# A change to a kernel

A Trainium2 kernel in Tile. Each change is traced through the code before it is run; then its result is given, and at the end why.

## The inputs

From the reference program:

~~~python
kernel_name = 'mk_gnn_preln_d1_gnn_r8_ce48a6'
_drawn_inputs = setup_inputs
def setup_inputs(seed: int=0):
    np.random.seed(seed)
    _w = jnp.asarray
    def _rec_inputs():
        import jax
        import jax.numpy as jnp
        _gk = jax.random.key(seed)
        x = -0.000202 + 1 * jax.random.normal(jax.random.fold_in(_gk, 1), (12500, 128), jnp.float32)
        src = jax.random.randint(jax.random.fold_in(_gk, 2), (400000,), 0, 12500, jnp.int32)
        dst = jax.random.randint(jax.random.fold_in(_gk, 3), (400000,), 0, 12500, jnp.int32)
        _o = jnp.argsort(dst, stable=True)
        src = src[_o]
        dst = dst[_o]
        edge_attr_32 = 0.000196303 + 1.00016 * jax.random.normal(jax.random.fold_in(_gk, 11), (400000, 32), jnp.float32)
        return (x, src, dst, edge_attr_32)
    x, src, dst, edge_attr_32 = _rec_inputs()
    def _L0_gnn_setup():
        import jax, jax.numpy as jnp
        import numpy as np
        N, E = (6250, 100000)
        ND, ED, OD = (128, 32, 128)
        key = jax.random.key(seed)
        ks = jax.random.split(key, 12)
        inp = {'x': jax.random.normal(ks[0], (N, ND), dtype=jnp.float32), 'ei': jax.random.randint(ks[1], (2, E), 0, N, dtype=jnp.int64), 'ea': jax.random.normal(ks[2], (E, ED), dtype=jnp.float32), 'w1': jax.random.normal(ks[3], (2 * ND + ED, OD), dtype=jnp.float32) / np.sqrt(2 * ND + ED), 'b1': jnp.zeros((OD,), dtype=jnp.float32), 'w2': jax.random.normal(ks[4], (OD, OD), dtype=jnp.float32) / np.sqrt(OD), 'b2': jnp.zeros((OD,), dtype=jnp.float32), 'w_ih': jax.random.normal(ks[5], (OD, 3 * ND), dtype=jnp.float32) / np.sqrt(OD), 'b_ih': jnp.zeros((3 * ND,), dtype=jnp.float32), 'w_hh': jax.random.normal(ks[6], (ND, 3 * ND), dtype=jnp.float32) / np.sqrt(ND), 'b_hh': jnp.zeros((3 * ND,), dtype=jnp.float32)}
        return inp
    _L0_gnn_all = _L0_gnn_setup()
    _L0_gnn_in = {k: v for k, v in _L0_gnn_all.items() if k in ('w1', 'b1', 'w2', 'b2', 'w_ih', 'b_ih', 'w_hh', 'b_hh')}
    del _L0_gnn_all
    return {'x': x, 'src': src, 'dst': dst, 'edge_attr_32': edge_attr_32, 'L0_gnn_w1': _L0_gnn_in['w1'], 'L0_gnn_b1': _L0_gnn_in['b1'], 'L0_gnn_w2': _L0_gnn_in['w2'], 'L0_gnn_b2': _L0_gnn_in['b2'], 'L0_gnn_w_ih': _L0_gnn_in['w_ih'], 'L0_gnn_b_ih': _L0_gnn_in['b_ih'], 'L0_gnn_w_hh': _L0_gnn_in['w_hh'], 'L0_gnn_b_hh': _L0_gnn_in['b_hh']}
def setup_inputs(seed=0):
    import zlib
    import numpy as np
    out = dict(_drawn_inputs(seed))
    spreads = {'L0_gnn_b1': (0.0, 0.1),
     'L0_gnn_b2': (0.0, 0.1),
     'L0_gnn_b_ih': (0.0, 0.766),
     'L0_gnn_b_hh': (0.0, 0.8)}
    factors = {}
    for name, (base, spread) in spreads.items():
        noise = np.random.default_rng([zlib.crc32(name.encode()), seed]).standard_normal(out[name].shape)
        drawn = base * np.exp(spread * noise) if base else spread * noise
        out[name] = jnp.asarray(drawn.astype(out[name].dtype))
    for name, factor in factors.items():
        out[name] = (out[name] * factor).astype(out[name].dtype)
    return out
~~~

## The kernel

This version passes the check below.

~~~python
from contextlib import ExitStack
import concourse.bass as bass
import concourse.tile as tile
from concourse import mybir
from concourse._compat import with_exitstack
from concourse.masks import make_identity
F32 = mybir.dt.float32
F16 = mybir.dt.float16
I32 = mybir.dt.int32
I16 = mybir.dt.int16
ET = mybir.EngineType
AF = mybir.ActivationFunctionType
ALU = mybir.AluOpType
AX = mybir.AxisListType
N, E, D, DE = 12500, 400000, 128, 32
T = E // 128
SUP = 20
GRP = 4
GPS = SUP // GRP
SUP0 = T % SUP
NS = T // SUP + 1
W = 128 - DE
LAST = N - W
NT = -(-N // 128)
NFULL = N // 128
BAT = (4,) + (8,) * 11 + (NFULL - 92, 1)
RAW = 16
GBUFS = 18
EARLY = 9
PLACE = 8
STEP = 32
SPREAD = {"act": 24, "dve": 17}
NR = 12672
@with_exitstack
def tile_gnn(ctx: ExitStack, tc: tile.TileContext, x, src, srcT, dstT, eaT, w1, b1, w2T, b2,
             wih, bih, whh, bhh, out):
    nc = tc.nc
    ctx.enter_context(tc.manual_schedule())
    const = ctx.enter_context(tc.tile_pool(name="const", bufs=1))
    gp = ctx.enter_context(tc.tile_pool(name="gp", bufs=GBUFS))
    p2 = ctx.enter_context(tc.tile_pool(name="p2", bufs=2))
    p4 = ctx.enter_context(tc.tile_pool(name="p4", bufs=4))
    p3i = ctx.enter_context(tc.tile_pool(name="p3i", bufs=3))
    early = ExitStack()
    ge = early.enter_context(tc.tile_pool(name="ge", bufs=EARLY, side="right"))
    ps2 = ctx.enter_context(tc.tile_pool(name="ps2", bufs=2, space=bass.MemoryType.PSUM))
    ps1 = ctx.enter_context(tc.tile_pool(name="ps1", bufs=1, space=bass.MemoryType.PSUM))
    dram = ctx.enter_context(tc.tile_pool(name="dram", bufs=1, space=bass.MemoryType.DRAM))
    groups = []
    def tiles(k):
        return (0 if k == 0 else SUP0 + (k - 1) * SUP, SUP0 + k * SUP)
    for k in range(NS):
        t, end = tiles(k)
        while t < end:
            n = min(GRP, end - t)
            groups.append((k, t, n))
            t += n
    NG = len(groups)
    first = {}
    last = {}
    for g, (k, t, n) in enumerate(groups):
        first.setdefault(k, g)
        last[k] = g
    JOBS0 = 2 * EARLY + GBUFS
    mode, order = {}, {}
    for m, n in SPREAD.items():
        order[m] = []
    lo = JOBS0 + 30
    slots = sorted(((i + 0.5) / n, m) for m, n in SPREAD.items() for i in range(n))
    for i, (_, m) in enumerate(slots):
        g = lo + int((i + 0.5) * (NG - 4 - lo) / len(slots))
        mode[g] = m
        order[m].append(g)
    CH = PLACE * SUP
    src_i = {}
    def indices(c):
        if c * CH < T:
            n = min(CH, T - c * CH)
            src_i[c] = p3i.tile([128, CH], I32, name="src_i")
            nc.sync.dma_start(src_i[c][:, :n], srcT[:, c * CH:c * CH + n])
    indices(0)
    NPL = -(-NS // PLACE)
    dst_i = {}
    def dst_tile(c):
        if c >= NPL:
            return
        t0, t1 = tiles(c * PLACE)[0], tiles(min(NS, (c + 1) * PLACE) - 1)[1]
        dst_i[c] = p3i.tile([128, PLACE * SUP], I32, name="dst_i", bufs=2)
        nc.sync.dma_start(dst_i[c][:, :t1 - t0], dstT[:, t0:t1])
    ident = const.tile([128, 128], F32, name="ident")
    make_identity(nc, ident)
    iota = const.tile([128, W], F16, name="iota")
    nc.gpsimd.iota(iota, pattern=[[1, W]], base=0, channel_multiplier=0,
                   allow_small_or_imprecise_dtypes=True)
    A = dram.tile([N, D], F32, name="A")
    stats = [dram.tile([NT * 128, 1], F32, name=f"stats{i}") for i in range(2)]
    S = dram.tile([NR, D + 1], F32, name="S")
    G = {}
    def early_group(g):
        return g < EARLY or EARLY + GBUFS <= g < 2 * EARLY + GBUFS
    taker, rings = {}, {True: [], False: []}
    for g in range(NG):
        if g not in mode:
            ring = rings[early_group(g)]
            size = EARLY if early_group(g) else GBUFS
            taker[g] = ring[-size] if len(ring) >= size else -1
            ring.append(g)
    def gather(g):
        if g >= NG:
            return
        if g in mode:
            return
        k, t0, n = groups[g]
        pool = ge if early_group(g) else gp
        G[g] = pool.tile([128, GRP, D], F32, name="G")
        table = x if g < RAW else A
        for j in range(n):
            c, i = divmod(t0 + j, CH)
            nc.gpsimd.indirect_dma_start(
                out=G[g][:, j, :], out_offset=None, in_=table,
                in_offset=bass.IndirectOffsetOnAxis(ap=src_i[c][:, i:i + 1], axis=0))
    for g in range(RAW):
        gather(g)
    w1a = const.tile([128, D], F32, name="w1a")
    nc.scalar.dma_start(w1a, w1[0:128, :])
    eps = const.tile([128, 1], F32, name="eps")
    nc.vector.memset(eps, 1e-5)
    zero = const.tile([128, 1], F32, name="zero")
    nc.vector.memset(zero, 0.0)
    ones = const.tile([1, 128], F32, name="ones")
    nc.vector.memset(ones, 1.0)
    brow = const.tile([33, 512], F32, name="brow")
    nc.vector.memset(brow, 0.0)
    TOT = [const.tile([128, 2 * W], F32, name=f"TOT{i}") for i in range(2)]
    DEG = [const.tile([33, 2 * W], F32, name=f"DEG{i}") for i in range(2)]
    for i in range(2):
        nc.vector.memset(TOT[i], 0.0)
        nc.vector.memset(DEG[i], 0.0)
        nc.vector.memset(DEG[i][32:33, :W], 1.0)
    def bn(pool, xs, P, n):
        b = pool.tile([128, SUP, 6], F32, name="bn")
        mv = pool.tile([128, SUP, 2], F32, name="mv")
        for j in range(n):
            nc.vector.bn_stats(b[:P, j, :], xs(j))
        for j in range(n):
            nc.vector.bn_aggr(mv[:P, j, :], b[:P, j, :])
        return mv
    def bn_sqrt(pool, mv, P, n):
        s = pool.tile([128, SUP], F32, name="s")
        nc.scalar.activation(s[:P, :n], mv[:P, :n, 1], AF.Sqrt, bias=eps[:P, :])
        return mv, s
    def bn_fin(pool, st, mvs, P, n):
        mv, s = mvs
        y = pool.tile([128, SUP], F32, name="y")
        nc.vector.reciprocal(y[:P, :n], s[:P, :n])
        v = pool.tile([128, SUP], F32, name="v")
        nc.vector.tensor_scalar(v[:P, :n], mv[:P, :n, 1], 1e-5, -0.5, op0=ALU.add, op1=ALU.mult)
        nc.vector.tensor_tensor(v[:P, :n], v[:P, :n], y[:P, :n], op=ALU.mult)
        nc.vector.tensor_tensor(v[:P, :n], v[:P, :n], y[:P, :n], op=ALU.mult)
        nc.vector.scalar_tensor_tensor(st[:P, :n, 0], v[:P, :n], 1.5, y[:P, :n],
                                       op0=ALU.add, op1=ALU.mult)
        nc.vector.scalar_tensor_tensor(st[:P, :n, 1], mv[:P, :n, 0], -1.0, st[:P, :n, 0],
                                       op0=ALU.mult, op1=ALU.mult)
    def relu_norm(o, xi, st):
        nc.scalar.activation(o, xi, AF.Relu, bias=st[:, 1:2], scale=st[:, 0:1])
    st_all = const.tile([128, NT, 2], F32, name="st_all")
    nc.vector.memset(st_all[:, NFULL, :], 0.0)
    hT_all = const.tile([128, N], F32, name="hT_all")
    with tc.tile_pool(name="pp", bufs=3) as pp:
        bats = [(sum(BAT[:b]), n) for b, n in enumerate(BAT)]
        xs = {}
        def PB(b):
            return 128 if bats[b][0] < NFULL else N - NFULL * 128
        def nodes(t, i0, n, P):
            return t[i0 * 128:i0 * 128 + n * P, :].rearrange("(i p) f -> p i f", p=P)
        def load(b):
            if b < len(bats):
                i0, n = bats[b]
                P = PB(b)
                xs[b] = pp.tile([128, 8, D], F32, name="xs", bufs=5)
                nc.sync.dma_start(xs[b][:P, :n, :], nodes(x, i0, n, P))
        mvs, asb, todo = {}, {}, []
        def stat(b):
            if b < len(bats):
                i0, n = bats[b]
                mvs[b] = bn(pp, lambda j: xs[b][:PB(b), j, :], PB(b), n)
        def sqr(b):
            if b < len(bats):
                mvs[b] = bn_sqrt(pp, mvs[b], PB(b), bats[b][1])
        def fin(b):
            if b < len(bats):
                i0, n = bats[b]
                bn_fin(pp, st_all[:, i0:i0 + n, :], mvs.pop(b), PB(b), n)
        def evict():
            b, c, pa = todo.pop(0)
            i0, n = bats[b]
            P, e = PB(b), min(n, c + 4)
            nc.scalar.copy(asb[b][:P, c:e, :], pa[:P, :e - c, :])
            if e == n:
                nc.sync.dma_start(nodes(A, i0, n, P), asb[b][:P, :n, :])
        for b in range(4):
            load(b)
        w1b = const.tile([128, D], F32, name="w1b")
        nc.sync.dma_start(w1b, w1[128:256, :])
        wih_s = const.tile([128, 3 * D], F32, name="wih_s")
        nc.sync.dma_start(wih_s, wih)
        whh_s = const.tile([128, 3 * D], F32, name="whh_s")
        nc.sync.dma_start(whh_s, whh)
        w2T_s = const.tile([128, D], F32, name="w2T_s")
        nc.sync.dma_start(w2T_s, w2T)
        b2_s = const.tile([128, 1], F32, name="b2_s")
        nc.sync.dma_start(b2_s, b2.rearrange("(f o) -> f o", o=1))
        rows = const.tile([1, 6 * D + D], F32, name="rows")
        nc.sync.dma_start(rows[:, 0:384], bih.rearrange("(o f) -> o f", o=1))
        nc.sync.dma_start(rows[:, 384:768], bhh.rearrange("(o f) -> o f", o=1))
        nc.sync.dma_start(rows[:, 768:896], b1.rearrange("(o f) -> o f", o=1))
        RW = []
        for i in range(3):
            r = const.tile([128, D], F32, name=f"RW{i}")
            nc.sync.dma_start(r[W:128, :], w1[256:288, :])
            RW.append(r)
        indices(1)
        base_d = const.tile([1, NS - 1], I32, name="base_d")
        nc.sync.dma_start(base_d, dstT[0:1, SUP0::SUP])
        dst_tile(0)
        stat(0)
        sqr(0)
        fin(0)
        stat(1)
        sqr(1)
        chunks = [(b, c) for b, (i0, n) in enumerate(bats) for c in range(0, n, 4)]
        def mm(q):
            b, c = chunks[q]
            i0, n = bats[b]
            P = PB(b)
            pa = ps2.tile([128, GRP, D], F32, name="pre")
            for j in range(c, min(n, c + 4)):
                n0 = (i0 + j) * 128
                nc.tensor.matmul(pa[:P, j - c, :], hT_all[:, n0:n0 + P], w1a,
                                 start=True, stop=True)
            todo.append((b, c, pa))
        for q, (b, c) in enumerate(chunks):
            i0, n = bats[b]
            P, e = PB(b), min(n, c + 4)
            if c == 0:
                asb[b] = pp.tile([128, 8, D], F32, name="asb", bufs=2)
                stat(b + 2)
                fin(b + 1)
                load(b + 4)
            for j in range(c, e):
                relu_norm(xs[b][:P, j, :], xs[b][:P, j, :], st_all[:P, i0 + j, :])
            pt = ps2.tile([128, 512], F32, name="oh")
            for j in range(c, e):
                nc.tensor.transpose(pt[:, (j - c) * P:(j - c + 1) * P], xs[b][:P, j, :],
                                    ident[:P, :P])
            n0 = (i0 + c) * 128
            nc.vector.tensor_copy(hT_all[:, n0:n0 + (e - c) * P], pt[:, :(e - c) * P])
            if todo:
                evict()
            if q:
                mm(q - 1)
            if e == n:
                sqr(b + 2)
        evict()
        mm(len(chunks) - 1)
        evict()
        pt = ps2.tile([128, 512], F32, name="oh")
        stT = pp.tile([NT, 2, 128], F32, name="stT", bufs=1)
        for i in range(2):
            nc.tensor.transpose(pt[:NT, i * 128:(i + 1) * 128], st_all[:, :, i], ident)
        nc.vector.tensor_copy(stT.rearrange("i c p -> i (c p)"), pt[:NT, :256])
        for i in range(2):
            nc.sync.dma_start(stats[i].rearrange("(i p) o -> i (p o)", p=128), stT[:, i, :])
    p3 = ctx.enter_context(tc.tile_pool(name="p3", bufs=3, reuse_waits="tile"))
    base_f = const.tile([1, NS], F32, name="base_f")
    nc.vector.tensor_copy(base_f[:, 1:], base_d)
    nc.vector.memset(base_f[:, 0:1], 0.0)
    nc.vector.tensor_scalar(base_f, base_f, float(LAST), 0.0, op0=ALU.min, op1=ALU.max)
    base_i = const.tile([1, NS], I32, name="base_i")
    nc.vector.tensor_copy(base_i, base_f)
    base_b = const.tile([128, NS], F32, name="base_b")
    pm = ps1.tile([128, 512], F32, name="misc")
    nc.tensor.matmul(pm[:, :NS], ones, base_f, start=True, stop=True)
    nc.vector.tensor_copy(base_b, pm[:, :NS])
    dloc = const.tile([128, T], F16, name="dloc")
    lim = const.tile([128, 2, NPL], F32, name="lim")
    def place(c):
        if c >= NPL:
            return
        k0, k1 = c * PLACE, min(NS, (c + 1) * PLACE)
        t0, t1 = tiles(k0)[0], tiles(k1 - 1)[1]
        df = p2.tile([128, PLACE * SUP], F32, name="dst_f")
        nc.vector.tensor_copy(df[:, :t1 - t0], dst_i.pop(c)[:, :t1 - t0])
        if k0 == 0:
            nc.vector.tensor_copy(dloc[:, :SUP0], df[:, :SUP0])
        kb = max(k0, 1)
        tb = tiles(kb)[0]
        nc.vector.tensor_tensor(
            dloc[:, tb:t1].rearrange("p (k t) -> p k t", t=SUP),
            df[:, tb - t0:t1 - t0].rearrange("p (k t) -> p k t", t=SUP),
            base_b[:, kb:k1, None].to_broadcast([128, k1 - kb, SUP]), op=ALU.subtract)
        nc.vector.tensor_reduce(lim[:, 0, c:c + 1], dloc[:, t0:t1], AX.X, ALU.max)
        nc.vector.tensor_reduce(lim[:, 1, c:c + 1], dloc[:, t0:t1], AX.X, ALU.min)
    place(0)
    b1b = const.tile([128, D], F32, name="b1b")
    pm = ps1.tile([128, 512], F32, name="nd")
    nc.tensor.matmul(pm[:, :D], ones, rows[:, 768:896], start=True, stop=True)
    nc.vector.tensor_copy(b1b, pm[:, :D])
    w2ih = const.tile([128, 3 * D], F32, name="w2ih")
    delta_r = const.tile([1, NS - 1], F32, name="delta_r")
    delta_c = const.tile([1, NS - 1], F32, name="delta_c")
    delta_i = const.tile([1, NS - 1], I32, name="delta_i")
    def node_setup():
        nc.vector.tensor_tensor(delta_r, base_f[:, 1:], base_f[:, :-1], op=ALU.subtract)
        nc.vector.tensor_scalar(delta_c, delta_r, float(W), 0.0, op0=ALU.min, op1=ALU.max)
        nc.vector.tensor_copy(delta_i, delta_c)
        pm = ps1.tile([128, 512], F32, name="nd")
        nc.tensor.matmul(pm[:, :384], w2T_s, wih_s, start=True, stop=True)
        nc.vector.tensor_copy(w2ih, pm[:, :384])
        pm = ps1.tile([128, 512], F32, name="misc")
        nc.tensor.matmul(pm[0:1, :384], b2_s, wih_s, start=True, stop=True)
        nc.vector.tensor_copy(brow[0:1, :384], pm[0:1, :384])
        nc.vector.tensor_tensor(rows[:, 0:256], rows[:, 0:256], rows[:, 384:640], op=ALU.add)
        nc.vector.tensor_copy(brow[32:33, 0:384], rows[:, 0:384])
        nc.vector.tensor_copy(brow[32:33, 384:512], rows[:, 640:768])
    flag = const.tile([1, 1], I32, name="flag")
    def check_windows():
        m = const.tile([128, 2], F32, name="lim1")
        nc.vector.tensor_reduce(m[:, 0:1], lim[:, 0, :], AX.X, ALU.max)
        nc.vector.tensor_reduce(m[:, 1:2], lim[:, 1, :], AX.X, ALU.min)
        bad = const.tile([128, 2], F32, name="bad")
        nc.vector.tensor_scalar(bad[:, 0:1], m[:, 0:1], float(W - 1), None, op0=ALU.is_gt)
        nc.vector.tensor_scalar(bad[:, 1:2], m[:, 1:2], 0.0, None, op0=ALU.is_lt)
        one = const.tile([128, 1], F32, name="one")
        nc.vector.tensor_tensor(one, bad[:, 0:1], bad[:, 1:2], op=ALU.max)
        pm = ps1.tile([128, 512], F32, name="misc")
        nc.tensor.transpose(pm[0:1, :128], one, ident)
        f = const.tile([1, 4], F32, name="flags")
        nc.vector.tensor_reduce(f[:, 0:1], pm[0:1, :128], AX.X, ALU.max)
        nc.vector.tensor_tensor(delta_r, delta_r, delta_c, op=ALU.not_equal)
        nc.vector.tensor_reduce(f[:, 1:2], delta_r, AX.X, ALU.max)
        nc.vector.tensor_scalar(f[:, 2:3], base_f[:, NS - 1:NS], float(LAST), None,
                                op0=ALU.not_equal)
        nc.vector.tensor_reduce(f[:, 3:4], f[:, 0:3], AX.X, ALU.max)
        nc.vector.tensor_copy(flag, f[:, 3:4])
    Ls, xw, sw, hw, hwT, regs, dcol, OH, RT, HE, SEG = ({} for _ in range(11))
    def fetch(k):
        if k >= NS:
            return
        t0, t1 = tiles(k)
        Ls[k] = p3.tile([128, SUP * 128], F32, name="L", bufs=2)
        nc.sync.dma_start(Ls[k][W:128, :(t1 - t0) * 128], eaT[:, t0 * 128:t1 * 128])
    def fetch_window(k):
        if k >= NS:
            return
        b = nc.sync.value_load(base_i[0:1, k:k + 1], min_val=0, max_val=LAST)
        regs[k] = b
        xw[k] = p4.tile([W, D], F32, name="xw")
        nc.sync.dma_start(xw[k], x[bass.ds(b, W), :])
        sw[k] = p4.tile([W, 2], F32, name="sw")
        for i in range(2):
            nc.sync.dma_start(sw[k][:, i:i + 1], stats[i][bass.ds(b, W), :])
        dcol[k] = p4.tile([W, GPS], F32, name="dcol")
    def window(k):
        if k >= NS:
            return
        hw[k] = p4.tile([W, D], F32, name="hw")
        relu_norm(hw[k], xw[k], sw[k])
        yield
        pm = ps1.tile([128, 512], F32, name="misc")
        nc.tensor.transpose(pm[:, :W], hw[k], ident[:W, :W])
        yield
        hwT[k] = p4.tile([128, W], F32, name="hwT")
        nc.scalar.copy(hwT[k], pm[:, :W])
        yield
        pm = ps1.tile([128, 512], F32, name="misc")
        nc.tensor.matmul(pm[:W, :D], hwT[k], w1b, start=True, stop=True)
        yield
        nc.vector.tensor_tensor(RW[k % 3][:W, :], pm[:W, :D], b1b[:W, :], op=ALU.add)
    def onehot(g):
        if g >= NG:
            return
        k, t0, n = groups[g]
        OH[g] = gp.tile([128, GRP, W], F32, name="OH", bufs=7)
        nc.vector.tensor_tensor(
            OH[g][:, :n, :], dloc[:, t0:t0 + n, None].to_broadcast([128, n, W]),
            iota[:, None, :].to_broadcast([128, n, W]), op=ALU.is_equal)
    def raw_h(g):
        if g < RAW:
            for j in range(groups[g][2]):
                relu_norm(G[g][:, j, :], G[g][:, j, :], HE[g][:, j, :])
    def raw_stats(g):
        if g < RAW:
            n = groups[g][2]
            HE[g] = bn_sqrt(p2, bn(p2, lambda j: G[g][:, j, :], 128, n), 128, n)
    def raw_fin(g):
        if g < RAW:
            n = groups[g][2]
            st = p2.tile([128, GRP, 2], F32, name="st_raw", bufs=4)
            bn_fin(p2, st[:, :n, :], HE[g], 128, n)
            HE[g] = st
    PT, PP = {}, {}
    def flip(g):
        if g >= NG:
            return
        k, t0, n = groups[g]
        PT[g] = ps2.tile([128, 512], F32, name="oh")
        for j in range(n):
            nc.tensor.transpose(PT[g][:W, j * 128:(j + 1) * 128], OH[g][:, j, :], ident)
    def unflip(g):
        if g >= NG:
            return
        k, t0, n = groups[g]
        c0 = (t0 - tiles(k)[0]) * 128
        nc.scalar.activation(Ls[k][:W, c0:c0 + n * 128], PT.pop(g)[:W, :n * 128], AF.Copy,
                             accum_out=dcol[k][:, g - first[k]:g - first[k] + 1])
        if g < RAW:
            pt = ps1.tile([128, 512], F32, name="misc")
            for j in range(n):
                nc.tensor.transpose(pt[:, j * 128:(j + 1) * 128], G[g][:, j, :], ident)
            hT = p3.tile([128, 512], F32, name="hTe", bufs=2)
            nc.vector.tensor_copy(hT[:, :n * 128], pt[:, :n * 128])
            HE[g] = hT
    def pre(g):
        if g >= NG:
            return
        k, t0, n = groups[g]
        c0 = (t0 - tiles(k)[0]) * 128
        PP[g] = ps2.tile([128, GRP, D], F32, name="pre")
        for j in range(n):
            nc.tensor.matmul(PP[g][:, j, :], Ls[k][:, c0 + j * 128:c0 + (j + 1) * 128],
                             RW[k % 3], start=True, stop=g not in HE)
            if g in HE:
                nc.tensor.matmul(PP[g][:, j, :], HE[g][:, j * 128:(j + 1) * 128], w1a,
                                 start=False, stop=True)
    def plus(g):
        if g >= NG or g in HE:
            return
        n = groups[g][2]
        X = p3.tile([128, GRP, D], F32, name="X", bufs=2)
        nc.vector.tensor_tensor(X[:, :n, :], PP[g][:, :n, :], G.pop(g)[:, :n, :], op=ALU.add)
        PP[g] = X
    def relu(g):
        if g >= NG:
            return
        n = groups[g][2]
        RT[g] = p3.tile([128, GRP, D], F32, name="R", bufs=3)
        nc.scalar.activation(RT[g][:, :n, :], PP.pop(g)[:, :n, :], AF.Relu)
        G.pop(g, None)
        HE.pop(g, None)
    def seg(g):
        k, t0, n = groups[g]
        if g == first[k]:
            SEG[k] = ps2.tile([128, 512], F32, name="seg")
        for j in range(n):
            nc.tensor.matmul(SEG[k][:, :W], RT[g][:, j, :], OH[g][:, j, :],
                             start=(g == first[k] and j == 0), stop=(g == last[k] and j == n - 1))
        RT.pop(g)
        OH.pop(g)
    def carry(k, pm):
        cur, prv = TOT[k % 2], TOT[(k + 1) % 2]
        dcur, dprv = DEG[k % 2], DEG[(k + 1) % 2]
        if k == 0:
            nc.vector.tensor_copy(cur[:, :W], SEG[k][:, :W])
            nc.vector.tensor_copy(dcur[0:1, :W], pm[0:1, :W])
        else:
            d = nc.vector.value_load(delta_i[0:1, k - 1:k], min_val=0, max_val=W)
            nc.vector.tensor_tensor(cur[:, :W], SEG[k][:, :W], prv[:, bass.ds(d, W)], op=ALU.add)
            nc.vector.tensor_tensor(dcur[0:1, :W], pm[0:1, :W], dprv[0:1, bass.ds(d, W)],
                                    op=ALU.add)
    def gates_mm(pn, S, dg, hT):
        nc.tensor.matmul(pn[:W, :], dg, brow, start=True, stop=False)
        yield
        nc.tensor.matmul(pn[:W, 0:256], hT, whh_s[:, 0:256], start=False, stop=False)
        nc.tensor.matmul(pn[:W, 384:512], hT, whh_s[:, 256:384], start=False, stop=False)
        yield
        nc.tensor.matmul(pn[:W, 0:384], S, w2ih, start=False, stop=True)
    def gates(pn, h, xi):
        rz = p2.tile([W, 256], F32, name="rz")
        nc.scalar.activation(rz, pn[:W, 0:256], AF.Sigmoid)
        yield
        t = p2.tile([W, D], F32, name="t")
        nc.vector.tensor_tensor(t, rz[:, 0:128], pn[:W, 384:512], op=ALU.mult)
        nc.vector.tensor_tensor(t, t, pn[:W, 256:384], op=ALU.add)
        yield
        nn = p2.tile([W, D], F32, name="nn")
        nc.scalar.activation(nn, t, AF.Tanh)
        yield
        d = p2.tile([W, D], F32, name="d")
        nc.vector.tensor_tensor(d, h, nn, op=ALU.subtract)
        nc.vector.tensor_tensor(d, d, rz[:, 128:256], op=ALU.mult)
        o = p2.tile([W, D], F32, name="o")
        nc.vector.tensor_tensor(o, xi, nn, op=ALU.add)
        nc.vector.tensor_tensor(o, o, d, op=ALU.add)
        yield o
    def node(k):
        ng = last[k] - first[k] + 1
        ds1 = p2.tile([W, 1], F32, name="ds1")
        nc.vector.tensor_reduce(ds1, dcol[k][:, :ng], AX.X, ALU.add)
        pn = ps1.tile([128, 512], F32, name="nd")
        nc.tensor.matmul(pn[0:1, :W], ds1, ident[:W, :W], start=True, stop=True)
        yield
        carry(k, pn)
        yield
        for _ in gates_mm(pn, TOT[k % 2][:, :W], DEG[k % 2][:, :W], hwT[k]):
            yield
        yield
        yield
        for o in gates(pn, hw[k], xw[k]):
            yield
        nc.sync.dma_start(out[bass.ds(regs[k], W), :], o)
    pj = []
    late = ExitStack()
    def one_by_one(m, g):
        k, t0, n = groups[g]
        et = {"act": ET.Activation, "dve": ET.DVE}[m]
        ix = pj[0].tile([1, GRP * 128], I32, name="ix", bufs=1)
        nc.sync.dma_start(ix[:, :n * 128],
                          src[t0 * 128:(t0 + n) * 128].rearrange("(o e) -> o e", o=1))
        yield
        i16 = pj[0].tile([1, GRP * 128], I16, name=f"i16_{m}")
        nc.vector.tensor_copy(i16[:, :n * 128], ix[:, :n * 128])
        HE[g] = pj[0].tile([128, GRP * 128], F32, name=f"HE_{m}")
        for e0 in range(0, n * 128, STEP):
            _, vals = nc.values_load_multi_w_load_instructions(
                i16[0:1, e0:e0 + STEP], engines=[et], min_val=0, max_val=N - 1,
                skip_runtime_bounds_check_because="src holds numbers of nodes")
            for i, v in enumerate(vals):
                e = e0 + i
                if m == "act":
                    nc.scalar.copy(HE[g][:, e:e + 1], hT_all[:, bass.ds(v, 1)])
                else:
                    nc.vector.tensor_tensor(HE[g][:, e:e + 1], hT_all[:, bass.ds(v, 1)],
                                            zero, op=ALU.add)
            yield
    jobs = {}
    for m, gl in order.items():
        start = JOBS0
        for g in gl:
            jobs.setdefault(start, []).append((m, g, g - 4 - start))
            start = g - 4
    live = {}
    PH = 4
    def run_jobs(g, phase):
        if g == JOBS0 and phase == 0:
            early.close()
            pj.append(late.enter_context(tc.tile_pool(name="pj", bufs=2, side="right")))
        if phase == 0:
            for m, q, span in jobs.get(g, ()):
                steps = 2 + groups[q][2] * 128 // STEP
                live[m] = [one_by_one(m, q), g, span, steps, 0]
        for m, job in list(live.items()):
            it, start, span, steps, done = job
            want = -(-steps * ((g - start) * PH + phase + 1) // (span * PH))
            while job[4] < want:
                job[4] += 1
                if next(it, "end") == "end":
                    del live[m]
                    break
    asked = [RAW]
    def gathers(g):
        while asked[0] < NG and (asked[0] in mode or taker[asked[0]] < g):
            gather(asked[0])
            asked[0] += 1
    def run(it):
        for _ in it:
            pass
    gathers(0)
    fetch_window(0)
    fetch(0)
    fetch_window(1)
    fetch(1)
    run(window(0))
    run(window(1))
    for g in range(6):
        if g < 5:
            onehot(g)
        raw_stats(g)
        if g >= 1:
            raw_fin(g - 1)
            raw_h(g - 1)
        if 4 <= g:
            pre(g - 4)
        if 1 <= g < 5:
            flip(g - 1)
        if 2 <= g < 5:
            unflip(g - 2)
    plus(0)
    relu(0)
    nodes_left = []
    windows_left = []
    steps_done = [0]
    for g in range(NG):
        k, t0, n = groups[g]
        j = g - first[k]
        gathers(g)
        if j == 0:
            if k:
                fetch(k + 1)
            fetch_window(k + 2)
            if k:
                windows_left.append(window(k + 1))
                nodes_left.append(node(k - 1))
        if j == 0 and k % PLACE == 1:
            dst_tile(k // PLACE + 1)
            indices(k // PLACE + 2)
        if j == 0 and k % PLACE == 3:
            place(k // PLACE + 1)
        if g == NG - 40:
            check_windows()
        def held(g):
            if g < RAW - 6 and steps_done[0] == 3:
                return False
            steps_done[0] += 1
            return True
        def step(left):
            if next(left[0], "end") == "end":
                left.pop(0)
        def other(phase):
            run_jobs(g, phase)
            if windows_left and phase % 2 == 0:
                step(windows_left)
            if nodes_left and (phase % 2 or len(nodes_left) > 1) and held(g):
                step(nodes_left)
        other(0)
        raw_fin(g + 5)
        raw_stats(g + 6)
        onehot(g + 5)
        flip(g + 4)
        plus(g + 1)
        raw_h(g + 5)
        other(1)
        unflip(g + 3)
        pre(g + 2)
        other(2)
        relu(g + 1)
        seg(g)
        if g == 0:
            node_setup()
        other(3)
    nodes_left.append(node(NS - 1))
    for it in nodes_left:
        for _ in it:
            pass
    late.close()
    fb = ctx.enter_context(tc.tile_pool(name="fb", bufs=1, side="right"))
    def general_setup():
        z = fb.tile([128, 11 * (D + 1)], F32, name="z")
        nc.vector.memset(z, 0.0)
        Sv = S.rearrange("(p r) f -> p (r f)", p=128)
        for i in range(9):
            nc.sync.dma_start(Sv[:, i * 11 * (D + 1):(i + 1) * 11 * (D + 1)], z)
        low = fb.tile([128, 128], F32, name="low")
        nc.gpsimd.iota(low, pattern=[[-1, 128]], base=0, channel_multiplier=1,
                       allow_small_or_imprecise_dtypes=True)
        nc.vector.tensor_scalar(low, low, 0.0, None, op0=ALU.is_gt)
        spare = fb.tile([128, 1], F32, name="spare")
        nc.gpsimd.iota(spare, pattern=[[1, 1]], base=N, channel_multiplier=1,
                       allow_small_or_imprecise_dtypes=True)
        return low, spare
    def rows_of(o, table, idx):
        nc.gpsimd.indirect_dma_start(
            out=o, out_offset=None, in_=table,
            in_offset=bass.IndirectOffsetOnAxis(ap=idx[:, 0:1], axis=0))
    def general_edges(i, low, spare):
        isrc = fb.tile([128, 1], I32, name="isrc")
        nc.sync.dma_start(isrc, srcT[:, bass.ds(i, 1)])
        idst = fb.tile([128, 1], I32, name="idst")
        nc.sync.dma_start(idst, dstT[:, bass.ds(i, 1)])
        ea = fb.tile([128, 128], F32, name="ea")
        nc.sync.dma_start(ea[W:128, :], eaT[:, bass.ds(i * 128, 128)])
        ag = fb.tile([128, D], F32, name="ag")
        rows_of(ag, A, isrc)
        xd = fb.tile([128, D], F32, name="xd")
        rows_of(xd, x, idst)
        sd = [fb.tile([128, 1], F32, name=f"sd{i}") for i in range(2)]
        for i in range(2):
            rows_of(sd[i], stats[i], idst)
        nc.scalar.activation(xd, xd, AF.Relu, bias=sd[1], scale=sd[0])
        pm = ps1.tile([128, 512], F32, name="misc")
        nc.tensor.transpose(pm[:, :D], xd, ident)
        hT = fb.tile([128, D], F32, name="hT")
        nc.vector.tensor_copy(hT, pm[:, :D])
        pn = ps1.tile([128, 512], F32, name="nd")
        nc.tensor.matmul(pn[:, :D], hT, w1b, start=True, stop=False)
        nc.tensor.matmul(pn[:, :D], ea[W:128, :], RW[0][W:128, :], start=False, stop=True)
        R = fb.tile([128, D + 1], F32, name="R1")
        nc.vector.tensor_tensor(ag, ag, b1b, op=ALU.add)
        nc.vector.tensor_tensor(ag, ag, pn[:, :D], op=ALU.add)
        nc.scalar.activation(R[:, :D], ag, AF.Relu)
        nc.vector.memset(R[:, D:D + 1], 1.0)
        df = fb.tile([128, 1], F32, name="df")
        nc.vector.tensor_copy(df, idst)
        dw = fb.tile([128, 128], F32, name="dw")
        nc.vector.tensor_copy(dw, df.to_broadcast([128, 128]))
        pm = ps1.tile([128, 512], F32, name="misc")
        nc.tensor.transpose(pm[:, :128], dw, ident)
        M = fb.tile([128, 128], F32, name="M")
        nc.vector.tensor_tensor(M, pm[:, :128], dw, op=ALU.is_equal)
        pn = ps1.tile([128, 512], F32, name="nd")
        nc.tensor.matmul(pn[:, :D + 1], M, R, start=True, stop=True)
        nc.vector.tensor_tensor(M, M, low, op=ALU.mult)
        cnt = fb.tile([128, 1], F32, name="cnt")
        nc.vector.tensor_reduce(cnt, M, AX.X, ALU.max)
        mv = fb.tile([128, 1], F32, name="mv1")
        nc.vector.tensor_tensor(mv, spare, df, op=ALU.subtract)
        nc.vector.tensor_tensor(mv, mv, cnt, op=ALU.mult)
        nc.vector.tensor_tensor(mv, mv, df, op=ALU.add)
        ito = fb.tile([128, 1], I32, name="ito")
        nc.vector.tensor_copy(ito, mv)
        sg = fb.tile([128, D + 1], F32, name="sg")
        rows_of(sg, S, idst)
        nc.vector.tensor_tensor(sg, sg, pn[:, :D + 1], op=ALU.add)
        nc.gpsimd.indirect_dma_start(
            out=S, out_offset=bass.IndirectOffsetOnAxis(ap=ito[:, 0:1], axis=0),
            in_=sg, in_offset=None)
    def general_nodes(sl):
        xn = fb.tile([W, D], F32, name="xn")
        nc.sync.dma_start(xn, x[sl, :])
        sn = fb.tile([W, 2], F32, name="sn")
        for i in range(2):
            nc.sync.dma_start(sn[:, i:i + 1], stats[i][sl, :])
        Sn = fb.tile([W, D + 1], F32, name="Sn")
        nc.sync.dma_start(Sn, S[sl, :])
        h = fb.tile([W, D], F32, name="hn")
        relu_norm(h, xn, sn)
        pm = ps1.tile([128, 512], F32, name="misc")
        nc.tensor.transpose(pm[:, 0:W], h, ident[:W, :W])
        nc.tensor.transpose(pm[:, 128:128 + W], Sn[:, :D], ident[:W, :W])
        nc.tensor.transpose(pm[0:1, 256:256 + W], Sn[:, D:D + 1], ident[:W, :W])
        hT = fb.tile([128, W], F32, name="hnT")
        nc.vector.tensor_copy(hT, pm[:, 0:W])
        ST = fb.tile([128, W], F32, name="SnT")
        nc.vector.tensor_copy(ST, pm[:, 128:128 + W])
        nc.vector.tensor_copy(DEG[0][0:1, :W], pm[0:1, 256:256 + W])
        pn = ps1.tile([128, 512], F32, name="nd")
        for _ in gates_mm(pn, ST, DEG[0][:, :W], hT):
            pass
        for o in gates(pn, h, xn):
            pass
        nc.sync.dma_start(out[sl, :], o)
    f = nc.values_load(flag[0:1, 0:1], min_val=0, max_val=1)
    with tc.If(f == 1):
        consts = general_setup()
        with tc.For_i(0, T, 1) as i:
            general_edges(i, *consts)
        with tc.For_i(0, N // W, 1) as i:
            general_nodes(bass.ds(i * W, W))
        general_nodes(slice(LAST, N))
_OUTS = [((12500, 128), 'float32')]
def kernel(**inputs):
    import numpy as _np
    import concourse.bacc as _bacc
    import concourse.tile as _tile
    from concourse import mybir as _mybir
    from concourse.bass_utils import run_bass_kernel_spmd as _run
    a = {k: _np.asarray(v) for k, v in inputs.items()}
    ins = {
        "x": a["x"],
        "src": a["src"],
        "srcT": a["src"].reshape(T, 128).T,
        "dstT": a["dst"].reshape(T, 128).T,
        "eaT": a["edge_attr_32"].T,
        "w1": a["L0_gnn_w1"],
        "b1": a["L0_gnn_b1"],
        "w2T": a["L0_gnn_w2"].T,
        "b2": a["L0_gnn_b2"],
        "wih": a["L0_gnn_w_ih"],
        "bih": a["L0_gnn_b_ih"],
        "whh": a["L0_gnn_w_hh"],
        "bhh": a["L0_gnn_b_hh"],
    }
    nc = _bacc.Bacc("TRN2", target_bir_lowering=False, num_devices=1)
    arrays, args = {}, []
    for name, v in ins.items():
        v = _np.ascontiguousarray(v)
        arrays[f"in_{name}"] = v
        args.append(nc.dram_tensor(f"in_{name}", v.shape, _mybir.dt.from_np(v.dtype),
                                   kind="ExternalInput").ap())
    for i, (shape, dtype) in enumerate(_OUTS):
        dt = _mybir.dt.from_np(_np.dtype(dtype))
        args.append(nc.dram_tensor(f"out_{i}", shape, dt, kind="ExternalOutput").ap())
    with _tile.TileContext(nc) as tc:
        tile_gnn(tc, *args)
    r = _run(nc, [arrays], core_ids=[0])
    return r.results[0]["out_0"]
~~~

## The check

Each version is built for the chip and then run in the instruction-level simulator with its race detector on. The run must end, and the outputs must be finite and agree with the reference within bounds. A version can fail by a data race, a semaphore race, a deadlock, NaN or inf, wrong values, a read of memory that it has not written, or a refusal by the build. The simulator fills memory that was never written with NaN and refuses most reads of bytes that still belong to an earlier tile. Tile gives a tile its slot at its first write; tiles of one tag take their slots in the order in which the code first writes them, while other ready work may be reordered; a deadlock over slots is found when the kernel is built.

## Change 1, to the kernel above

~~~diff
--- before.py
+++ after.py
@@ -28,7 +28,8 @@
 GBUFS = 18
 EARLY = 9
 PLACE = 8
-STEP = 32
+LOAD = 16
+STEP = 4
 SPREAD = {"act": 24, "dve": 17}
 NR = 12672
 @with_exitstack
@@ -66,11 +67,13 @@
     for m, n in SPREAD.items():
         order[m] = []
     lo = JOBS0 + 30
-    slots = sorted(((i + 0.5) / n, m) for m, n in SPREAD.items() for i in range(n))
-    for i, (_, m) in enumerate(slots):
-        g = lo + int((i + 0.5) * (NG - 4 - lo) / len(slots))
-        mode[g] = m
-        order[m].append(g)
+    for m, n in SPREAD.items():
+        for i in range(n):
+            g = lo + int((i + 0.5) * (NG - 4 - lo) / n)
+            while g in mode:
+                g += 1
+            mode[g] = m
+            order[m].append(g)
     CH = PLACE * SUP
     src_i = {}
     def indices(c):
@@ -514,16 +517,16 @@
     def one_by_one(m, g):
         k, t0, n = groups[g]
         et = {"act": ET.Activation, "dve": ET.DVE}[m]
-        ix = pj[0].tile([1, GRP * 128], I32, name="ix", bufs=1)
+        ix = pj[0].tile([1, GRP * 128], I32, name=f"ix_{m}", bufs=1)
         nc.sync.dma_start(ix[:, :n * 128],
                           src[t0 * 128:(t0 + n) * 128].rearrange("(o e) -> o e", o=1))
         yield
         i16 = pj[0].tile([1, GRP * 128], I16, name=f"i16_{m}")
         nc.vector.tensor_copy(i16[:, :n * 128], ix[:, :n * 128])
         HE[g] = pj[0].tile([128, GRP * 128], F32, name=f"HE_{m}")
-        for e0 in range(0, n * 128, STEP):
+        for e0 in range(0, n * 128, LOAD):
             _, vals = nc.values_load_multi_w_load_instructions(
-                i16[0:1, e0:e0 + STEP], engines=[et], min_val=0, max_val=N - 1,
+                i16[0:1, e0:e0 + LOAD], engines=[et], min_val=0, max_val=N - 1,
                 skip_runtime_bounds_check_because="src holds numbers of nodes")
             for i, v in enumerate(vals):
                 e = e0 + i
@@ -532,7 +535,8 @@
                 else:
                     nc.vector.tensor_tensor(HE[g][:, e:e + 1], hT_all[:, bass.ds(v, 1)],
                                             zero, op=ALU.add)
-            yield
+                if i % STEP == STEP - 1:
+                    yield
     jobs = {}
     for m, gl in order.items():
         start = JOBS0
~~~

### Trace

1. The hunks in order.
 - Constants: `STEP = 32` becomes `LOAD = 16` and `STEP = 4`.
 - Slot choice: `mode` and `order` are filled per engine at even spacing, with `while g in mode: g += 1`. This moves the groups that skip the gather, and so touches `taker`, `rings`, `jobs`, and the reuse of `G` slots.
 - The `ix` tag becomes `ix_act` and `ix_dve`, each [1, 512] I32 with `bufs=1`, in pool `pj`.
 - The load width becomes 16 values of `i16` per call, with the range stepping by `LOAD`.
 - The yield moves inside the value loop, after every fourth value.

2. Base numbers. T = 3125, SUP0 = 5, NS = 157. Supertile 0 has groups of 4 and 1 tiles, and the other 156 have five groups of 4, so NG = 2 + 780 = 782. JOBS0 = 18 + 18 = 36, lo = 66, NG - 4 - lo = 712.

3. Slots by hand. For act the spacing is 712/24 = 29.67, with offsets 14, 44, 74, 103, 133, 163, 192, 222, 252, 281, 311, 341, 370, 400, 430, 459, 489, 519, 548, 578, 608, 637, 667, 697. That gives groups 80, 110, 140, 169 ... 763. For dve the spacing is 41.88, with offsets 20, 62, 104, 146, 188, 230, 272, 314, 356 (355 if rounding falls short), 397, 439, 481, 523, 565, 607, 649, 691. That gives groups 86, 128, 170 ... 757. No number is shared, so the `while` never moves a group. Each `order[m]` rises. Two neighbouring pairs exist: 169 act with 170 dve, and 673 dve with 674 act.

4. Does each job finish before its group is used? `steps = 2 + groups[q][2] * 128 // STEP` = 2 + 128 = 130 for n = 4, and every chosen group has n = 4. The generator yields once after the DMA, then 32 loads times 4 yields = 128, so 129 yields and a 130th `next` that returns "end". The count agrees. In the old form it was 1 + 16 yields plus the end = 18 = 2 + 512/32.

5. Trips of `run_jobs`. First act job: start 36, span 80 - 4 - 36 = 40. At g = 36, phase 0, want = ceil(130·1/160) = 1, which issues the DMA into `ix_act`. A middle point, g = 56, phase 0: ceil(130·81/160) = 66. At g = 75, phase 2: ceil(130·159/160) = 130, and the job is deleted. Group 76 starts the job for 110, so `live["act"]` is never overwritten while unfinished. Later act spans are 29 or 30 groups, 116 or 120 calls for 130 steps. Some calls take two steps, which the `while job[4] < want` loop does. The last act job, for 763, ends at g = 758.

6. First reader of `HE[80]`: `pre(g + 2)` at g = 78, after the last write was traced at g = 75. `HE[g]` is set at the second step, and `plus` and `pre` test `g in HE` only near the group itself. `raw_h` and `raw_fin` act only for g < 16. Every column e = 0..511 is written: e0 = 0, 16, ..., 496 with i = 0..15. No NaN column is left.

7. Do neighbouring job groups break a ring? `HE_act` and `HE_dve` are separate tags of two slots. The next job of one engine starts at g - 4 and takes the other slot; the one after starts some 29 groups later, long after `pre` read the first. For `pre` in PSUM with two slots, the iteration g = 168 runs `pre(170)` into the slot of 168. That slot's reader, `plus(168)`, was traced at g = 167. `pre(171)` at g = 169 takes the slot of 169, whose reader `relu(169)` was traced at g = 168. No reader is traced after the writer that needs its slot, so no cycle arises.

8. Gathers. `taker` is computed after `mode` is complete and takes `ring[-18]` over the groups that do gather. With 169 and 170 both skipped, the reach ahead becomes about 20 groups. `gathers` waits for `taker[asked[0]] < g`, and `plus(taker)` was traced at iteration taker - 1, so the slot's last reader precedes the new writer in code order. All job groups are at 80 or above, so the early rings (0 to 8 and 27 to 35) are unchanged.

9. Are `src_i` tiles present for that reach? At k = 8m + 1 the tile position is 160m + 5 and `indices(m + 2)` is traced. Gathers reach about 20·4 = 80 tiles ahead plus a few, so they need at most c = m + 1 until well after that point. The third slot then holds chunk m - 1, which ended at 160m, so it is no longer read by new gathers. The chunks suffice.

10. Space. `pj` per partition: two `ix` tags of 2048 = 4096, `i16` 2 tags × 2 × 1024 = 4096, `HE` 2 tags × 2 × 2048 = 8192, in all 16384 bytes. It sits on the right side, where `early.close()` has just freed `ge`: 9 × 2048 = 18432 bytes. It was 14336 before. Fits without needing other room. The last readers of `ge` (group 35) were traced at g = 34.

11. `ix` hazards. Each tag has one slot. The next DMA into `ix_act` comes at the next job's first step; the reader `tensor_copy(i16, ix)` was the previous job's second step on VectorE. Splitting the tag removes sharing between jobs and adds no name without a writer: `src` fills `ix[:, :512]` before the copy.

12. Are loaded values intact across a yield? Formerly 32 values were loaded and consumed with nothing between. Now 16 values live across up to three yields, while on VectorE `carry` runs `nc.vector.value_load(delta_i...)`. These are distinct values that the code holds in `vals`, and register allocation goes by liveness in the layer beneath. The peak is 16 plus 1 or a few address temporaries, below the former 32. On ScalarE no other value load is printed in the main loop. The two engines have separate registers. No hand-written register is rewritten, so a stale value is not shown by the code.

13. Operand legality. `i16[0:1, e0:e0 + 16]` starts at multiples of 32 bytes, aligned for 2-byte elements. The copies still read and write SBUF [128, 1] fp32 columns; the VectorE form has `hT_all`, `zero` and the output all starting at partition 0. The two SBUF inputs share a quadrant, so the Trainium skill's VectorE page condition for a hang is not met.

14. Same-engine order. The finer slices put `relu`, `unflip`, `onehot` and `plus` between the column copies. These touch other tiles. The matmuls in `pre` wait on all writers of `HE[g]` through tracked dependencies, and those writers were traced earlier, so no engine waits on something queued behind its own wait. The `i16` conversion on VectorE waits for the SP DMA traced one step earlier. In the SP queue that DMA waits only for the previous `ix` reader, traced some 29 groups before.

15. Weighing. Values are unchanged: a job group gets h·w1a from `hT_all`, a gathered group gets the same product from `A`. The riskiest new access is the use of loaded values after a yield on VectorE with `carry` between. It is closed by `for i, v in enumerate(vals)`, which keeps distinct values, and by the smaller `LOAD = 16`. Step counts, slots and space all close. The forecast is that the version passes, with residual doubt only in register handling that is not printed.

Verdict before the run: it passes the check (chance of passing: 88 in 100).

### Result

The version deadlocked.

~~~text
DeadlockException: Deadlock detected!
Tile xw_56741 (needed by I-56742, InstDMACopy from kernel.py::362) is waiting for a slot of tag 'xw' (without tag= or offset=, a tile's tag is its name) of pool 'p4' (bufs=4); all of that tag's slots are held by xw_54005, xw_54718, xw_55400, xw_56066.
Tile G_57027 (needed by I-57030, InstDMACopy from kernel.py::122) is waiting for a slot of tag 'G' (without tag= or offset=, a tile's tag is its name) of pool 'gp' (bufs=18); all of that tag's slots are held by G_54427, G_54561, G_54694, G_54822, G_54971, G_55107, G_55241, G_55376, G_55676, G_55808, G_55942, G_56042, G_56207, G_56351, G_56524, G_56654, G_56717, G_56883.
If the tiles on a line above must be live at the same time, raise bufs= for their tag or give some of them another tag.
  line 787, in kernel: with _tile.TileContext(nc) as tc:
~~~

## Trying a fix

The SP queue stops at xw (`fetch_window`), the Pool queue at G. Nodes settle to an eleven-step cycle whose tenth step, the last reader of `xw[k-2]`, falls in phase 0 of `first[k]`, after `run_jobs`. The act job for 466 starts at 432 = `first[87]` with span 30: ceil(130/120) = 2, so `STEP = 4` puts the `ix_act` DMA and the VectorE `i16` copy before that reader. The copy waits for the DMA, queued behind `fetch_window(89)`; that waits for the four-slot ring's `xw[85]`, whose reader is queued behind the copy. `plus(433)`, which frees the 18-slot G ring, is likewise behind it. The same start recurs at 462. The repair must trace the node step first; moving `run_jobs` last in `other` does so for every job and keeps `STEP = 4`.

~~~diff
--- before.py
+++ after.py
@@ -622,9 +622,9 @@
                 left.pop(0)
         def other(phase):
-            run_jobs(g, phase)
             if windows_left and phase % 2 == 0:
                 step(windows_left)
             if nodes_left and (phase % 2 or len(nodes_left) > 1) and held(g):
                 step(nodes_left)
+            run_jobs(g, phase)
         other(0)
         raw_fin(g + 5)
~~~

At 432 and 462 the last `xw` reader now precedes the `i16` copy on VectorE, so `fetch_window` gets its slot, the `ix_act` DMA follows and the copy can proceed. Job counts, tiles and space stay the same; jobs still end by phase 3 of group q - 5, before `pre(q)`. `early.close()` still precedes the first job tile. The remaining risk is a hidden fault in values held across yields, which seems small. Chance of passing: 88 in 100.

The patched version passed the check.

The pass confirms that the new order removes the deadlock; the patched version was not run on a chip. The patch cures the fault and keeps the whole change. It gives up only the job's place ahead of window and node steps in each call. The job that starts at 492, with span 29, takes two steps in its first call as well, and the new order covers it too. The groups follow from the code, since the printed message names no group number. "The repair must trace the node step first" is too strict: by the code, a fifth `xw` slot would also let `fetch_window(89)` proceed.

## Why change 1 failed

On in-order queues, a slot's last reader must be traced before any work on its engine that depends on a DMA behind the slot's next writer. The early hold in `held` leaves the backlog that moves `node`'s tenth step past the fetch. Before the change, 18 steps made a job's first call take one step, so the VectorE copy came in a later phase, behind that reader.

On a chip. The build stops while the instructions are being ordered, so no program exists and nothing reaches a chip.

The trace in hindsight. Step 14 is wrong: "In the SP queue that DMA waits only for the previous `ix` reader". Its clause "no engine waits on something queued behind its own wait" is false for the same reason, and so is step 15's claim that the slots close. Step 14 ignored the in-order queue, where `nc.sync.dma_start(xw[k], x[bass.ds(b, W), :])` can stand just ahead. Step 5 computed 130 steps against 116 or 120 calls and saw double steps, but did not evaluate the first call of a later act job. For span 40 `want` is 1, and that was the only start checked.

No step visited the `p4` ring. Counting `node`'s yields against the calls of `step`, with `held` included, would have shown step ten landing after the fetch that needs its slot. Step 11's remark about `ix` slots is true but does not cover this wait.

To carry over. When a change makes interleaved jobs advance more steps per call, evaluate the first call of every span, and check whether a DMA and its consumer now both precede the reader that frees a slot awaited earlier on that DMA's queue.
